# A change to a kernel

A Trainium2 kernel in raw Bass. Each change is traced through the code before it is run; then its result is given, and at the end why.

## The inputs

The reference program's inputs, by name, type and shape:

~~~text
x: float32 [8, 1, 224, 224]
L0_tok_W: float32 [256, 49]
L0_tok_b: float32 [256]
L0_tok_pos: float32 [1, 1024, 256]
L0_attn_w_qkv: float32 [768, 256]
L0_attn_b_qkv: float32 [768]
L0_attn_w_proj: float32 [256, 256]
L0_attn_b_proj: float32 [256]
L0_attn_scale: float32 []
L0_attn_riem_scale: float32 []
L0_attn_grassman_scale: float32 []
L0_attn_bn_gamma: float32 [24]
L0_attn_bn_beta: float32 [24]
L0_attn_bn_mean: float32 [24]
L0_attn_bn_var: float32 [24]
L0_attn_conv_w: float32 [8, 24]
L0_attn_conv_b: float32 [8]
L0_ffn_gamma: float32 [256]
L0_ffn_beta: float32 [256]
L0_ffn_Wr: float32 [256, 8]
L0_ffn_br: float32 [8]
L0_ffn_W1: float32 [8, 256, 512]
L0_ffn_b1: float32 [8, 512]
L0_ffn_W2: float32 [8, 512, 256]
L0_ffn_b2: float32 [8, 256]
~~~

## The kernel

This version passes the check below. Parts that the changes do not touch are left out, as marked.

~~~python
from contextlib import ExitStack
import concourse.bass as bass
from concourse import mybir
F32 = mybir.dt.float32
F16 = mybir.dt.float16
ALU = mybir.AluOpType
ACT = mybir.ActivationFunctionType
AX_X = mybir.AxisListType.X
ds = bass.ds
P = 128
B = 8
N = 1024
C = 256
H = 8
HD = C // H
NT = N // P
TILES = B * NT
CK = C // P
PD = 49
E = 8
F = 512
# ... lines 22 to 29 stand in the diff
    def __init__(self, sem, per=1, credit=0):
        self.sem, self.per, self.credit = sem, per, credit
    def start(self, eng):
        eng.sem_inc(self.sem, self.per * self.credit)
    def done(self, t):
        return (t + (1 + self.credit)) * self.per
    def freed(self, t, depth):
        assert depth <= self.credit
        return (t + (1 + self.credit - depth)) * self.per
class Maker:
    def __init__(self, nc, ctx, prefix):
        self.nc, self.ctx, self.prefix = nc, ctx, prefix
    def sb(self, name, shape, dt=F32):
        return self.ctx.enter_context(self.nc.sbuf_tensor(f"{self.prefix}_{name}", shape, dt))
    def ps(self, name, shape, dt=F32):
        return self.ctx.enter_context(self.nc.psum_tensor(f"{self.prefix}_{name}", shape, dt))
    def count(self, name, per=1, credit=0):
        return Count(self.ctx.enter_context(self.nc.semaphore(f"{self.prefix}_{name}")), per, credit)
def embed_and_project(nc, a, dr, hs):
    with ExitStack() as ctx:
# ... lines 50 to 81 left out
        weights = m.count("weights", 16 * 6)
# ... lines 83 to 111 left out
        block = ctx.enter_context(nc.Block())
# ... lines 113 to 119 left out
        def load_patches(eng, b, half):
            c = slice(half * N // 2, (half + 1) * N // 2)
            eng.dma_start(pat[:, c], a["pat"][b if isinstance(b, int) else ds(b, 1), :, c]).then_inc(pat_in[half].sem, 16)
        @block.sync
        def _(sp):
            load_patches(sp, 0, 0)
            load_patches(sp, 0, 1)
            sp.dma_start(tok_w[:], a["tok_w"]).then_inc(weights.sem, 16)
            sp.dma_start(pos_b[:], a["pos"]).then_inc(weights.sem, 16)
            sp.dma_start(tok_b[:], a["tok_b"]).then_inc(weights.sem, 16)
            sp.dma_start(w_qkv[:], a["w_qkv"]).then_inc(weights.sem, 16)
# ... lines 131 to 162 left out
        def _(pool):
            nc.gpsimd.memset(mhalf[:], -0.5).then_inc(half_ready.sem, 1)
            nc.gpsimd.memset(eps[:], EPS).then_inc(half_ready.sem, 1)
            pool.wait_ge(half_ready.sem, 2)
            with pool.Fori(0, TILES // 4) as quad:
                for t in range(4):
                    T = quad * 4 + t
                    pool.wait_ge(mv_done.sem, mv_done.done(T))
                    nc.gpsimd.tensor_tensor(veps[:, t:t + 1], mv[:, t, 1:2], eps[:], ALU.add).then_inc(ve_done.sem, 1)
                    pool.wait_ge(ve_done.sem, ve_done.done(T))
                    nc.gpsimd.tensor_tensor(rstd[:, t:t + 1], veps[:, t:t + 1], mhalf[:], ALU.pow).then_inc(rstd_done.sem, 1)
        @block.scalar
        def _(act):
# ... lines 176 to 189 left out
            def body(b, first, last):
                for t in range(NT):
                    if t in (0, 4) and not last:
                        act.wait_ge(tok_mm.sem, tok_mm.done(b * NT + t + 3))
                        load_patches(act, b + 1, t // 4)
                    if t < NT - 1 or not last:
                        z_t(*at(b, t + 1))
                    if t or not first:
                        qk_t(*at(b, t - 1))
                    if t == 0:
                        act.wait_ge(qk_done.sem, qk_done.done(b * NT))
                        act.wait_ge(top_store.sem, top_store.freed(b, 1))
                        nc.scalar.copy(top[:], qk[0:HD, 0, :]).then_inc(top_done.sem, 1)
# ... lines 203 to 206 left out
        def _(dve):
# ... lines 208 to 255 left out
            def body(b, first, last):
                for t in range(NT):
                    tail(*at(b, t))
                    if t < NT - 1 or not last:
                        z_low(*at(b, t + 1))
                    if t < NT - 2 or not last:
                        normed(*at(b, t + 2))
                    if t < NT - 3 or not last:
                        head(*at(b, t + 3))
                    if t or not first:
                        low_part(*at(b, t - 1))
# ... lines 267 to 275 left out
        def _(pe):
# ... lines 277 to 315 left out
            def body(b, first, last):
                for t in range(NT):
                    qkv(*at(b, t))
                    if t < NT - 1 or not last:
                        z_t(*at(b, t + 1))
                    if t or not first:
                        grams(*at(b, t - 1))
                    if t < NT - 4 or not last:
                        tokens(*at(b, t + 4))
# ... lines 325 to 330 left out
def orthonormal_operands(nc, a, dr):
    with ExitStack() as ctx:
# ... lines 333 to 349 left out
        rden = m.sb("rden", [P, HD])
# ... lines 351 to 357 left out
        ps = [m.ps(f"ps{k}", [P, 512]) for k in range(4)]
# ... lines 359 to 369 left out
        rden_done = m.count("rden_done")
        w_done = m.count("w_done")
        ot_done = m.count("ot_done")
# ... lines 373 to 379 left out
        rh_done = m.count("rh_done")
        rl_done = m.count("rl_done")
        mm = m.count("mm", credit=16)
# ... lines 383 to 385 left out
        block = ctx.enter_context(nc.Block())
        @block.sync
        def _(sp):
# ... lines 389 to 429 left out
        def _(pool):
# ... lines 431 to 455 left out
        def _(dve):
            lo_o.start(dve)
            dve.wait_ge(loaded.sem, loaded.done(0))
            for step in range(HD + LAG):
# ... lines 460 to 470 left out
                if n > 0:
                    dve.wait_ge(piv_done.sem, j + 1)
                    nc.vector.reciprocal(rpiv[:, j:j + 1], piv[:, j:j + 1]).then_inc(rpiv_done.sem, 1)
# ... lines 474 to 478 left out
                if n > 0:
                    dve.wait_ge(rpiv_done.sem, j + 1)
                    nc.vector.tensor_scalar(lcol[:, j, j + 1:HD], g[:, j, j + 1:HD], rpiv[:, j:j + 1], None,
                                            ALU.mult).then_inc(col_done.sem, 1)
                if i >= 0 and k > 0:
                    dve.wait_ge(rbeta_done.sem, i + 1)
                    nc.vector.scalar_tensor_tensor(den[:, i:i + 1], rbeta[:, i:i + 1], piv[:, i:i + 1], top[:, i, i:i + 1],
                                                   ALU.mult, ALU.subtract).then_inc(den_done.sem, 1)
                    nc.vector.scalar_tensor_tensor(w[:, 0:k], g[:, i, i + 1:HD], rbeta[:, i:i + 1], top[:, i, i + 1:HD],
                                                   ALU.mult, ALU.subtract).then_inc(w_done.sem, 1)
                if n > 0:
                    dve.wait_ge(col_done.sem, j + 1)
                    og = outer_g[:, 0:n * n].rearrange("p (i k) -> p i k", i=n)
                    nc.vector.tensor_tensor(og, lcol[:, j, j + 1:HD].unsqueeze(2).broadcast_to([P, n, n]),
                                            g[:, j:j + 1, j + 1:HD].broadcast_to([P, n, n]), ALU.mult).then_inc(og_done.sem, 1)
                if i >= 0 and k > 0:
                    dve.wait_ge(den_done.sem, i + 1)
                    nc.vector.reciprocal(rden[:, i:i + 1], den[:, i:i + 1]).then_inc(rden_done.sem, 1)
# ... lines 497 to 500 left out
                if i >= 0 and k > 0:
                    ot = outer_t[:, 0:k * k].rearrange("p (i k) -> p i k", i=k)
                    dve.wait_ge(rden_done.sem, i + 1)
                    dve.wait_ge(w_done.sem, i + 1)
                    nc.vector.scalar_tensor_tensor(ot, top[:, i + 1:HD, i:i + 1].broadcast_to([P, k, k]), rden[:, i:i + 1],
                                                   w[:, 0:k].unsqueeze(1).broadcast_to([P, k, k]), ALU.mult, ALU.mult
                                                   ).then_inc(ot_done.sem, 1)
                    dve.wait_ge(ot_done.sem, i + 1)
# ... lines 509 to 512 left out
            nc.vector.tensor_tensor(lt[:].rearrange("p k i -> p i k"), li[:], rbeta[:].unsqueeze(2).broadcast_to([P, HD, HD]),
                                    ALU.mult).then_inc(out_done.sem, 1)
            with dve.Fori(0, B // 2) as b2:
                for s in range(2):
                    b = b2 * 2 + s
                    dve.wait_ge(rt_in[s].sem, rt_in[s].done(b2))
                    dve.wait_ge(mm.sem, mm.done(8 * b - 1))
                    nc.vector.tensor_scalar(rt_hi[:], rt[:, s], GR, None, ALU.mult).then_inc(rh_done.sem, 1)
                    dve.wait_ge(rh_done.sem, rh_done.done(b))
                    nc.vector.scalar_tensor_tensor(rt_lo[:], rt[:, s], GR, rt_hi[:], ALU.mult, ALU.subtract
                                                   ).then_inc(rl_done.sem, 1)
# ... lines 524 to 531 left out
        def _(act):
            with act.Fori(0, B // 2) as b2:
                for s in range(2):
                    b = b2 * 2 + s
                    act.wait_ge(stores[s].sem, stores[s].freed(b2, 1))
                    for x in range(4):
                        for h in range(2):
                            act.wait_ge(mm.sem, mm.done(b * 8 + (2 * x + h)))
                            nc.scalar.copy(hi[:, s, x, h * 512:(h + 1) * 512], ps[(2 * x + h) % 4][:]).then_inc(hi_o.sem, 1)
        @block.tensor
        def _(pe):
            mm.start(pe)
            with pe.Fori(0, B // 2) as b2:
                for s in range(2):
                    b = b2 * 2 + s
                    pe.wait_ge(qt_in[s].sem, qt_in[s].done(b2))
                    pe.wait_ge(rl_done.sem, rl_done.done(b))
                    for x in range(4):
                        for h in range(2):
                            pe.wait_ge(lo_o.sem, lo_o.freed(b * 8 + (2 * x + h), 4))
                            c = slice(h * 512, (h + 1) * 512)
                            g = x % 2 * 2 + x // 2
                            for n, (r, part) in enumerate(((rt_hi, 0), (rt_hi, 1), (rt_lo, 0))):
                                last = pe.matmul(ps[(2 * x + h) % 4][:], r[:, g, :], qt[:, s, part, x, c], start=(n == 0), stop=(n == 2))
                            last.then_inc(mm.sem, 1)
def attention(nc, a, dr, hs):
    with ExitStack() as ctx:
        m = Maker(nc, ctx, "p3")
        NB = B * NT
        ident = m.sb("ident", [P, P])
        w_proj = m.sb("w_proj", [P, CK, C])
        b_proj = m.sb("b_proj", [P, 1, C])
        mix_w = m.sb("mix_w", [P, 3, H])
# ... lines 565 to 634 stand in the diff
            body(0, True, False)
            with eng.Fori(1, NB - 1) as blk:
                body(blk, False, False)
            body(NB - 1, False, True)
# ... lines 639 to 749 stand in the diff
                ins.then_inc(fold, 1)
                dve.wait_ge(fold, steps[0])
            dve.wait_ge(consts.sem, consts.done(0))
# ... lines 753 to 759 stand in the diff
            for n, w in ((2, 0), (3, 1)):
                link(nc.vector.tensor_tensor(cw[:, w], mix_w[:], coef[:, n].unsqueeze(2).broadcast_to([P, 3, H]), ALU.mult))
# ... lines 762 to 778 stand in the diff
            def shift(s, g):
                c = slice(g % 2, g % 2 + 1)
                dve.wait_ge(mx_done.sem, mx_done.done(2 * s + 1))
                nc.vector.tensor_scalar(mxc[:, c], mx[:, g % 2, 0:1], mx[:, g % 2, 1:2], const_x[:], ALU.max, ALU.add
# ... lines 783 to 927 stand in the diff
        NB = B * N // 512
        TB = 512 // P
        HT = F // P
        ident = m.sb("ident", [P, P])
        norm = m.sb("norm", [P, 2, CK])
        w_r = m.sb("w_r", [P, CK, E])
        b_r = m.sb("b_r", [P, E])
        b1 = m.sb("b1", [P, E, HT])
        b2 = m.sb("b2", [E, C])
        iota = m.sb("iota", [P, E])
        half = m.sb("half", [P, TB])
# ... lines 939 to 973 left out
        consts = m.count("consts", 16 * 7)
# ... lines 975 to 980 left out
        pool_set = m.count("pool_set")
# ... lines 982 to 1005 left out
        gh_done = m.count("gh_done", credit=4)
        gl_done = m.count("gl_done", credit=4)
# ... lines 1008 to 1011 left out
        block = ctx.enter_context(nc.Block())
        def blocks(eng, body):
            with eng.Fori(0, NB - 1) as blk:
                body(blk, False)
            body(NB - 1, True)
# ... lines 1017 to 1024 left out
        def _(sp):
# ... lines 1026 to 1032 left out
            def body(blk, last):
                if not last:
                    sp.wait_ge(acc_done.sem, acc_done.done(blk * YU + (TB - 1)))
                    sp.dma_start(hc[:], hs[:, ds(blk * TB + TB, TB), :]).then_inc(hc_in.sem, 16)
                sp.wait_ge(acc_done.sem, acc_done.done(blk * YU + (YU - 1)))
                sp.dma_start(out[ds(blk * TB, TB)].rearrange("t p c -> p t c"), o[:]).then_inc(stored.sem, 16)
# ... lines 1039 to 1041 left out
        def _(pool):
# ... lines 1043 to 1080 left out
        def _(act):
            gt_done.start(act)
            gh_done.start(act)
            def scaled(blk, c):
# ... lines 1085 to 1087 left out
                nc.scalar.activation(xf[:, c, :], ps_x[:], ACT.Identity, bias=norm[:, 1, c:c + 1],
                                     scale=norm[:, 0, c:c + 1]).then_inc(xf_done.sem, 1)
# ... lines 1090 to 1095 left out
            def high_part(blk):
                act.wait_ge(xf_done.sem, xf_done.done(2 * blk + 1))
                act.wait_ge(h_mm.sem, h_mm.freed(blk * (4 * E), 1))
                nc.scalar.copy(x_hi[:], xf[:]).then_inc(x_hi_done.sem, 1)
# ... lines 1100 to 1119 left out
            def body(blk, last):
                hidden(blk, 0)
                for e in range(E):
                    if e < E - 1:
                        hidden(blk, e + 1)
                    if not last and e in steps:
                        steps[e](blk + 1)
            blocks(act, body)
        @block.vector
        def _(dve):
# ... lines 1130 to 1158 left out
            def normalised(blk):
                hold(xt_mm, xt_mm.freed(2 * blk + 1, 2))
                centred(2 * blk + 1, z, xh, xh_done)
# ... lines 1162 to 1196 left out
            def low(blk, e):
# ... lines 1198 to 1226 left out
            def body(blk, last):
# ... lines 1228 to 1243 left out
        def _(pe):
# ... lines 1245 to 1269 left out
            def hidden(blk, e):
                if not isinstance(blk, int) or blk == 0:
                    wait_parts(pe, e)
                for t in range(HT):
                    u = blk * (4 * E) + (4 * e + t)
                    pe.wait_ge(gh_done.sem, gh_done.freed(u, 4))
# ... lines 1276 to 1282 left out
            def outputs(blk, e):
                for t in range(TB):
                    u = blk * YU + (4 * (e + 1) + t)
                    pe.wait_ge(acc_done.sem, acc_done.freed(u, 2))
# ... lines 1287 to 1290 left out
                    if t == 0:
                        pe.wait_ge(gl_done.sem, gl_done.done(blk * (4 * E) + (4 * e + 3)))
# ... lines 1293 to 1299 left out
            pe.wait_ge(consts.sem, consts.done(0))
            for k in sorted(steps):
                steps[k](0)
            def body(blk, last):
                pe.wait_ge(x_lo_done.sem, x_lo_done.done(blk))
                hidden(blk, 0)
                pe.wait_ge(gt_done.sem, gt_done.done(blk))
                outputs(blk, -1)
                for e in range(E):
                    if e < E - 1:
                        hidden(blk, e + 1)
                    outputs(blk, e)
                    if not last and e in steps:
                        steps[e](blk + 1)
            blocks(pe, body)
def program(nc, a, out):
    with ExitStack() as ctx:
# ... lines 1317 to 1325 left out
        dr = {
# ... lines 1327 to 1340 left out
def kernel(**inputs):
# ... lines 1342 to 1348 left out
    laid = {
        "pat": x,
        "tok_w": i["tok_W"].T,
        "pos": i["tok_pos"].reshape(NT, P, C).transpose(1, 0, 2),
        "tok_b": rows(i["tok_b"]),
        "w_qkv": i["attn_w_qkv"].T.reshape(CK, P, 3 * C).transpose(1, 0, 2),
        "b_qkv": rows(i["attn_b_qkv"]),
        "ident": np.eye(P, dtype=np.float32),
    }
    heads = [g * 4 + pr * 2 + hp for pr in range(2) for g in range(2) for hp in range(2)]
    kinds = lambda v: np.repeat(v.reshape(3, H)[:, heads].T, GS, axis=0)
    laid |= {
        "w_proj": i["attn_w_proj"].T.reshape(CK, P, C).transpose(1, 0, 2),
        "b_proj": rows(i["attn_b_proj"]).reshape(P, 1, C),
        "mix_w": np.repeat(i["attn_conv_w"].reshape(H, 3, H)[:, :, heads].transpose(2, 1, 0), GS, axis=0),
        "bn": np.stack([kinds(i["attn_bn_" + k]) for k in ("gamma", "beta", "mean", "var")]
# ... lines 1365 to 1370 stand in the diff
        "w_r": i["ffn_Wr"].reshape(CK, P, E).transpose(1, 0, 2),
        "b_r": rows(i["ffn_br"]),
        "b1": i["ffn_b1"].reshape(E, F // P, P).transpose(2, 0, 1),
        "b2": i["ffn_b2"],
        "iota": rows(np.arange(E, dtype=np.float32)),
        "w1": i["ffn_W1"].reshape(E, CK, P, F).transpose(2, 0, 1, 3).reshape(P, E, CK * F),
        "w2": i["ffn_W2"].reshape(E, F // P, P, C).transpose(2, 0, 1, 3).reshape(P, E, F // P * C),
    }
    nc = bacc.Bacc("TRN2", target_bir_lowering=False, num_devices=1)
    arrays, aps = {}, {}
    for name, v in laid.items():
        arrays[f"in_{name}"] = np.ascontiguousarray(v)
# ... lines 1383 to 1387 left out
~~~

## The check

Each version is built for the chip and then run in the instruction-level simulator with its race detector on. The run must end, and the outputs must be finite and agree with the reference within bounds. A version can fail by a data race, a semaphore race, a deadlock, NaN or inf, wrong values, a read of memory that it has not written, or a refusal by the build. The simulator fills memory that was never written with NaN and refuses most reads of bytes that still belong to an earlier tile. The race detector takes semaphore waits and drains, with what follows from them, as order. Queue order serves between TensorE's matmuls and transposes, except in the row-tile case below; on another engine it does not order a compute instruction's write after an earlier compute instruction's read, whatever the distance. It also counts as data races, when nothing orders them, two engines on one PSUM bank and 32-partition quadrant, reads included; two matmuls from different row tiles of one tiling mode into one bank and quadrant; and two Pool instructions in which different Q7 cores both read or both write the same 16 partitions, the cores being counted from each operand's start partition. A wait on an engine's compute instruction covers its earlier compute instructions. Most reads of SBUF or PSUM bytes last written under another tensor's name are refused, padding included.

## Change 1, to the kernel above

~~~diff
--- before.py
+++ after.py
@@ -22,8 +22,9 @@
 EPS = 1e-5
 WX = 64.0
 GR = 32.0
-MX = 16.0
+MX = 128.0
 DX = 1 / 8
+GX = 1 / 128
 GS = 16
 NG = P // GS
 class Count:
@@ -565,70 +566,74 @@
         bn = m.sb("bn", [P, 5, 3])
         mask = m.sb("mask", [P, GS])
         conv_b = m.sb("conv_b", [P, 1])
+        pick = m.sb("pick", [P, CK, P])
         half = m.sb("half", [P, 3])
         eps = m.sb("eps", [P, 3])
         ones = m.sb("ones", [P, 1])
-        one = m.sb("one", [P, 1], F16)
         coef = m.sb("coef", [P, 4, 3])
         cw = m.sb("cw", [P, 2, 3, H])
         mixer = m.sb("mixer", [P, 3, H, GS])
         shifter = m.sb("shifter", [P, 3, H, GS])
         const = m.sb("const", [P, 1])
+        const_x = m.sb("const_x", [P, 1])
+        mix_h = m.sb("mix_h", [P, 3, P], F16)
+        mix_l = m.sb("mix_l", [P, 3, P], F16)
         keys = m.sb("keys", [P, 2, 4, N], F16)
         v = m.sb("v", [P, NT, C])
-        q_in = m.sb("q_in", [P, 16, P], F16)
-        q_bd = m.sb("q_bd", [P, 16, NG, 2 * GS], F16)
-        mix_h = m.sb("mix_h", [P, 2, P], F16)
-        mix_l = m.sb("mix_l", [P, 2, P], F16)
-        const_x = m.sb("const_x", [P, 1])
-        s_h = m.sb("s_h", [P, 4, 2, 512], F16)
-        s_l = m.sb("s_l", [P, 4, 2, 512], F16)
-        s_dd = m.sb("s_dd", [P, 2, 512])
-        s_gg = m.sb("s_gg", [P, 4, 512])
+        q_bd = m.sb("q_bd", [P, 2, 16, 2, P // 2], F16)
+        s_h = m.sb("s_h", [P, 2, 3, 2, 512], F16)
+        s_l = m.sb("s_l", [P, 2, 3, 2, 512], F16)
+        dd = m.sb("dd", [P, 2, 512])
+        gg = m.sb("gg", [P, 2, 512])
         mx = m.sb("mx", [P, 2, 2])
         mxc = m.sb("mxc", [P, 2])
         bias = m.sb("bias", [P, 2])
         p = m.sb("p", [P, 2, N])
         pt = m.sb("pt", [P, NT, H, P])
-        sums = m.sb("sums", [P, 2, 2])
-        total = m.sb("total", [P, 2])
-        rden = m.sb("rden", [P, 2])
+        sums = m.sb("sums", [P, NG])
+        rden = m.sb("rden", [P, NG])
+        spread = m.sb("spread", [P, NG, GS])
+        rd = m.sb("rd", [P, CK, P])
         ot = m.sb("ot", [P, CK, P])
         delta = m.sb("delta", [P, 1, C])
         ps_d = m.ps("ps_d", [P, 2, 512])
-        ps_g = m.ps("ps_g", [P, 512])
+        ps_g = m.ps("ps_g", [P, 2, 512])
         ps_a = m.ps("ps_a", [P, 2, 512])
         ps_t = m.ps("ps_t", [P, NT, P])
-        ps_m = m.ps("ps_m", [P, 1, 512])
-        consts = m.count("consts", 16 * 7)
+        consts = m.count("consts", 16 * 8)
         set_up = m.count("set_up")
         pool_set = m.count("pool_set")
         fold = m.ctx.enter_context(nc.semaphore("p3_fold"))
         powed = m.count("powed")
-        k_in = {(kind, mh): m.count(f"k_in_{kind}{mh}", 64) for kind in range(2) for mh in range(2)}
+        shift_mm = m.count("shift_mm")
+        k_in = [m.count(f"k_in{kind}", 16 * 4) for kind in range(2)]
         v_in = m.count("v_in", 16)
-        qn_in = m.count("qn_in", 64)
-        qb_done = m.count("qb_done", credit=2)
-        d_mm = m.count("d_mm", credit=2 * NG)
-        g_mm = m.count("g_mm", credit=2 * NG)
-        mix_mm = m.count("mix_mm", credit=4)
-        tr_mm = m.count("tr_mm", credit=2)
-        pv_mm = m.count("pv_mm", credit=2)
+        q_in = [m.count(f"q_in{hf}", 16 * 4) for hf in range(2)]
+        d_mm = m.count("d_mm")
+        g_mm = m.count("g_mm")
+        mix_mm = m.count("mix_mm")
+        tr_mm = m.count("tr_mm")
+        pv_mm = m.count("pv_mm")
+        rd_mm = m.count("rd_mm")
         pj_mm = m.count("pj_mm")
-        dh_done = m.count("dh_done", 3)
-        dl_done = m.count("dl_done", credit=2)
-        gg_done = m.count("gg_done", credit=1)
-        dd_done = m.count("dd_done", credit=2)
+        dh_done = m.count("dh_done")
+        dd_done = m.count("dd_done")
+        gg_done = m.count("gg_done")
+        gh_done = m.count("gh_done")
+        dl_done = m.count("dl_done")
+        rh_done = m.count("rh_done")
+        rl_done = m.count("rl_done")
+        gl_done = m.count("gl_done")
         mx_done = m.count("mx_done")
         mxc_done = m.count("mxc_done")
         bias_done = m.count("bias_done")
-        p_done = m.count("p_done", credit=2)
-        total_done = m.count("total_done")
-        pt_done = m.count("pt_done", credit=1)
+        p_done = m.count("p_done")
+        pt_done = m.count("pt_done")
         rden_done = m.count("rden_done")
-        pn_done = m.count("pn_done")
-        otc_done = m.count("otc_done")
-        delta_done = m.count("delta_done", credit=1)
+        spread_done = m.count("spread_done")
+        rd_done = m.count("rd_done")
+        ot_done = m.count("ot_done")
+        delta_done = m.count("delta_done")
         h_done = m.count("h_done")
         block = ctx.enter_context(nc.Block())
         def blocks(eng, body):
@@ -639,111 +644,110 @@
         @block.sync
         def _(sp):
             for tile, name in ((ident, "ident"), (w_proj, "w_proj"), (b_proj, "b_proj"), (mix_w, "mix_w"), (bn, "bn"),
-                               (mask, "mask"), (conv_b, "conv_b")):
+                               (mask, "mask"), (conv_b, "conv_b"), (pick, "pick")):
                 sp.dma_start(tile[:], a[name]).then_inc(consts.sem, 16)
-            def queries(b, nb, blk):
-                col = sp.snap(nb * P) if not isinstance(nb, int) else nb * P
-                if blk is not None:
-                    sp.wait_ge(qb_done.sem, qb_done.done(2 * blk - 1))
+            def queries(b, nb, hf):
+                col = sp.snap(nb * P + hf * 64) if not isinstance(nb, int) else nb * P + hf * 64
                 for hp in range(2):
                     for dup in range(2):
                         r = hp * 64 + dup * HD
-                        sp.dma_start(q_in[r:r + HD], dr["queries"][ds(b, 1), hp * HD:(hp + 1) * HD, :, ds(col, P)]
-                                     ).then_inc(qn_in.sem, 16)
-            with sp.Fori(0, B) as b:
-                sp.wait_ge(qb_done.sem, qb_done.done(2 * NT * b - 1))
-                queries(b, 0, None)
-                for mh in range(2):
-                    for kind, sem in ((0, d_mm), (1, g_mm)):
-                        sp.wait_ge(sem.sem, sem.done(b * (2 * NG * NT) - 2 + mh))
-                        for hp in range(2):
-                            for part in range(2):
-                                r = hp * 64 + part * HD
-                                sp.dma_start(keys[r:r + HD, kind, :, mh * 512:(mh + 1) * 512],
-                                             dr["keys"][ds(b, 1), hp * HD:(hp + 1) * HD, kind, part, :, mh * 512:(mh + 1) * 512]
-                                             ).then_inc(k_in[kind, mh].sem, 16)
+                        sp.dma_start(q_bd[r:r + HD, hf, :, hp, :],
+                                     dr["queries"][ds(b, 1), hp * HD:(hp + 1) * HD, :, ds(col, 64)]
+                                     ).then_inc(q_in[hf].sem, 16)
+            def keys_of(b):
+                for kind in range(2):
+                    for hp in range(2):
+                        for part in range(2):
+                            r = hp * 64 + part * HD
+                            sp.dma_start(keys[r:r + HD, kind], dr["keys"][ds(b, 1), hp * HD:(hp + 1) * HD, kind, part]
+                                         ).then_inc(k_in[kind].sem, 16)
+            sp.wait_ge(pool_set.sem, 5)
+            queries(0, 0, 0)
+            keys_of(0)
+            queries(0, 0, 1)
+            sp.dma_start(v[:], dr["v"][ds(0, 1)]).then_inc(v_in.sem, 16)
+            def refill(b, nb, blk):
+                sp.wait_ge(g_mm.sem, g_mm.done(blk * NG - 5))
+                queries(b, nb, 0)
+                sp.wait_ge(g_mm.sem, g_mm.done(blk * NG - 1))
+                queries(b, nb, 1)
+            with sp.Fori(1, NT) as nb:
+                refill(0, nb, nb)
+            with sp.Fori(1, B) as b:
+                sp.wait_ge(g_mm.sem, g_mm.done(b * (NG * NT) - 5))
+                queries(b, 0, 0)
+                sp.wait_ge(g_mm.sem, g_mm.done(b * (NG * NT) - 1))
+                keys_of(b)
+                queries(b, 0, 1)
                 sp.wait_ge(pv_mm.sem, pv_mm.done(b * NT - 1))
                 sp.dma_start(v[:], dr["v"][ds(b, 1)]).then_inc(v_in.sem, 16)
                 with sp.Fori(1, NT) as nb:
-                    queries(b, nb, b * NT + nb)
+                    refill(b, nb, b * NT + nb)
         @block.gpsimd
         def _(pool):
-            qb_done.start(pool)
             nc.gpsimd.memset(q_bd[:], 0.0).then_inc(pool_set.sem, 1)
             nc.gpsimd.memset(half[:], -0.5).then_inc(pool_set.sem, 1)
             nc.gpsimd.memset(eps[:], EPS).then_inc(pool_set.sem, 1)
             nc.gpsimd.memset(ones[:], 1.0).then_inc(pool_set.sem, 1)
-            nc.gpsimd.memset(one[:], 1.0).then_inc(pool_set.sem, 1)
+            nc.gpsimd.memset(sums[:], 0.0).then_inc(pool_set.sem, 1)
             pool.wait_ge(pool_set.sem, 5)
             pool.wait_ge(consts.sem, consts.done(0))
             nc.gpsimd.tensor_tensor(coef[:, 0], bn[:, 3], eps[:], ALU.add).then_inc(powed.sem, 1)
             pool.wait_ge(powed.sem, 1)
             nc.gpsimd.tensor_tensor(coef[:, 1], coef[:, 0], half[:], ALU.pow).then_inc(powed.sem, 1)
-            pool.wait_ge(powed.sem, 2)
-            with pool.Fori(0, NB) as blk:
-                for hf in range(2):
-                    pool.wait_ge(qn_in.sem, qn_in.done(blk))
-                    pool.wait_ge(g_mm.sem, g_mm.freed(blk * (2 * NG) + (8 * hf + 7), 2 * NG))
-                    for hp in range(2):
-                        r = slice(hp * 64, hp * 64 + 64)
-                        src = q_in[r, :, hf * 64:hf * 64 + 64].rearrange("p x (g n) -> p x g n", g=4)
-                        last = nc.gpsimd.tensor_tensor(q_bd[r, :, 4 * hf:4 * hf + 4, hp * GS:(hp + 1) * GS], src, one[r].unsqueeze(2).unsqueeze(3).broadcast_to([64, 16, 4, GS]), ALU.mult)
-                    last.then_inc(qb_done.sem, 1)
-        @block.scalar
-        def _(act):
-            gg_done.start(act)
-            p_done.start(act)
-            def high_part(u, k):
-                act.wait_ge(d_mm.sem, d_mm.done(u))
-                act.wait_ge(mix_mm.sem, mix_mm.freed(u, 4))
-                nc.scalar.copy(s_h[:, k, 0, :], ps_d[:, k % 2, :]).then_inc(dh_done.sem, 1)
-            def squares(u, k):
-                act.wait_ge(dd_done.sem, dd_done.freed(u, 2))
-                nc.scalar.activation(s_dd[:, k % 2, :], ps_d[:, k % 2, :], ACT.Square, scale=DX).then_inc(dh_done.sem, 1)
-                nc.scalar.activation(s_h[:, k, 1, :], ps_d[:, k % 2, :], ACT.Square, scale=DX).then_inc(dh_done.sem, 1)
-            def grass(u, k):
-                act.wait_ge(g_mm.sem, g_mm.done(u))
-                act.wait_ge(mix_mm.sem, mix_mm.freed(u, 4))
-                nc.scalar.activation(s_gg[:, k, :], ps_g[:], ACT.Square).then_inc(gg_done.sem, 1)
-            def weights(s, g, mh):
-                if mh == 0:
-                    act.wait_ge(bias_done.sem, bias_done.done(s))
-                    act.wait_ge(tr_mm.sem, tr_mm.freed(s, 2))
-                nc.scalar.activation(p[:, g % 2, mh * 512:(mh + 1) * 512], ps_a[:, mh, :], ACT.Exp,
-                                     scale=1 / MX, bias=bias[:, g % 2:g % 2 + 1], accum_out=sums[:, g % 2, mh:mh + 1]
-                                     ).then_inc(p_done.sem, 1)
+            def low_parts(s, k, second):
+                pool.wait_ge(rh_done.sem, rh_done.done(s))
+                if second:
+                    pool.wait_ge(mix_mm.sem, mix_mm.done(2 * s - 3))
+                nc.gpsimd.tensor_tensor(s_l[:, k, 1], dd[:], s_h[:, k, 1], ALU.subtract).then_inc(rl_done.sem, 1)
+                pool.wait_ge(gh_done.sem, gh_done.done(s))
+                nc.gpsimd.tensor_tensor(s_l[:, k, 2], gg[:], s_h[:, k, 2], ALU.subtract).then_inc(gl_done.sem, 1)
             def body(blk, first, last):
                 for g in range(NG):
                     s = blk * NG + g
-                    more = not (last and g == NG - 1)
-                    k = 2 * ((g + 1) % 2)
-                    if more:
-                        high_part(2 * s + 2, k)
-                        squares(2 * s + 2, k)
-                        grass(2 * s + 2, k)
-                        high_part(2 * s + 3, k + 1)
-                    weights(s, g, 0)
-                    weights(s, g, 1)
-                    if more:
-                        squares(2 * s + 3, k + 1)
-                        grass(2 * s + 3, k + 1)
-                    if g == 2 and not first:
-                        outputs_t(blk - 1)
-            def outputs_t(blk):
-                act.wait_ge(pv_mm.sem, pv_mm.done(blk))
-                nc.scalar.copy(ot[:].rearrange("p c n -> p (c n)"), ps_m[:, 0, 0:CK * P]).then_inc(otc_done.sem, 1)
-            for u in range(2):
-                high_part(u, u)
-                squares(u, u)
-                grass(u, u)
+                    if not (last and g == NG - 1):
+                        low_parts(s + 1, (g + 1) % 2, g or not first)
+            low_parts(0, 0, False)
+            blocks(pool, body)
+        @block.scalar
+        def _(act):
+            def features(s, k, start, second):
+                act.wait_ge(d_mm.sem, d_mm.done(s))
+                if not start:
+                    act.wait_ge(rl_done.sem, rl_done.done(s - 1))
+                nc.scalar.activation(dd[:], ps_d[:], ACT.Square, scale=DX).then_inc(dd_done.sem, 1)
+                if second:
+                    act.wait_ge(mix_mm.sem, mix_mm.done(2 * s - 3))
+                nc.scalar.copy(s_h[:, k, 0], ps_d[:]).then_inc(dh_done.sem, 1)
+                act.wait_ge(g_mm.sem, g_mm.done(s))
+                nc.scalar.activation(s_h[:, k, 2], ps_g[:], ACT.Square, scale=GX).then_inc(gh_done.sem, 1)
+                if not start:
+                    act.wait_ge(gl_done.sem, gl_done.done(s - 1))
+                nc.scalar.activation(gg[:], ps_g[:], ACT.Square, scale=GX).then_inc(gg_done.sem, 1)
+            def weights(s, g, second, spread_of):
+                act.wait_ge(bias_done.sem, bias_done.done(s))
+                if second:
+                    act.wait_ge(tr_mm.sem, tr_mm.done(s - 2))
+                if spread_of is not None:
+                    act.wait_ge(rden_done.sem, rden_done.done(spread_of))
+                nc.scalar.activation(p[:, g % 2].rearrange("p (h n) -> p h n", h=2), ps_a[:], ACT.Exp, scale=1 / MX,
+                                     bias=bias[:, g % 2:g % 2 + 1], accum_out=sums[:, g:g + 1]).then_inc(p_done.sem, 1)
+            def denominators(blk):
+                act.wait_ge(rd_mm.sem, rd_mm.done(blk))
+                nc.scalar.copy(rd[:], ps_t[:, 4:6]).then_inc(rd_done.sem, 1)
+            def body(blk, first, last):
+                for g in range(NG):
+                    s = blk * NG + g
+                    if not (last and g == NG - 1):
+                        features(s + 1, (g + 1) % 2, False, g or not first)
+                    if g == 1 and not first:
+                        denominators(blk - 1)
+                    weights(s, g, g > 1 or not first, blk - 1 if g == 0 and not first else None)
+            features(0, 0, True, False)
             blocks(act, body)
-            outputs_t(NB - 1)
+            denominators(NB - 1)
         @block.vector
         def _(dve):
-            pt_done.start(dve)
-            delta_done.start(dve)
-            dl_done.start(dve)
-            dd_done.start(dve)
             steps = [0]
             def link(ins):
                 steps[0] += 1
@@ -753,7 +757,7 @@
             dve.wait_ge(powed.sem, 2)
             link(nc.vector.tensor_tensor(coef[:, 0], bn[:, 0], coef[:, 1], ALU.mult))
             link(nc.vector.tensor_tensor(coef[:, 2], coef[:, 0], bn[:, 4], ALU.mult))
-            for kind, by in enumerate((MX, MX / DX ** 2, MX / GR ** 4)):
+            for kind, by in enumerate((MX, MX / DX ** 2, MX / (GR ** 4 * GX ** 2))):
                 link(nc.vector.tensor_scalar(coef[:, 2, kind:kind + 1], coef[:, 2, kind:kind + 1], by, None, ALU.mult))
             link(nc.vector.tensor_tensor(coef[:, 3], bn[:, 2], coef[:, 0], ALU.mult))
             link(nc.vector.tensor_tensor(coef[:, 3], bn[:, 1], coef[:, 3], ALU.subtract))
@@ -762,17 +766,20 @@
                 for kind in range(3):
                     link(nc.vector.tensor_tensor((mixer, shifter)[w][:, kind], cw[:, w, kind].unsqueeze(2).broadcast_to([P, H, GS]),
                                                  mask[:].unsqueeze(1).broadcast_to([P, H, GS]), ALU.mult))
-            link(nc.vector.tensor_copy(mix_h[:], mixer[:, 0:2].rearrange("p k o n -> p k (o n)")))
-            nc.vector.tensor_tensor(mix_l[:], mixer[:, 0:2].rearrange("p k o n -> p k (o n)"), mix_h[:], ALU.subtract
+            link(nc.vector.tensor_copy(mix_h[:], mixer[:].rearrange("p k o n -> p k (o n)")))
+            nc.vector.tensor_tensor(mix_l[:], mixer[:].rearrange("p k o n -> p k (o n)"), mix_h[:], ALU.subtract
                                     ).then_inc(set_up.sem, 1)
-            dve.wait_ge(pv_mm.sem, 2)
-            link(nc.vector.tensor_tensor(const[:], ps_m[:, 0, 0:1], conv_b[:], ALU.add))
+            dve.wait_ge(shift_mm.sem, 1)
+            link(nc.vector.tensor_tensor(const[:], ps_t[:, 0, 0:1], conv_b[:], ALU.add))
             link(nc.vector.tensor_scalar(const_x[:], const[:], MX, None, ALU.mult))
-            def low_dots(u, k):
-                dve.wait_ge(dh_done.sem, dh_done.done(u))
-                nc.vector.tensor_tensor(s_l[:, k, 0, :], ps_d[:, k % 2, :], s_h[:, k, 0, :], ALU.subtract).then_inc(dl_done.sem, 1)
-            def low_squares(k):
-                nc.vector.tensor_tensor(s_l[:, k, 1, :], s_dd[:, k % 2, :], s_h[:, k, 1, :], ALU.subtract).then_inc(dd_done.sem, 1)
+            def low_dots(s, k):
+                dve.wait_ge(dh_done.sem, dh_done.done(s))
+                nc.vector.tensor_tensor(s_l[:, k, 0], ps_d[:], s_h[:, k, 0], ALU.subtract).then_inc(dl_done.sem, 1)
+            def high_squares(s, k, second):
+                dve.wait_ge(dd_done.sem, dd_done.done(s))
+                if second:
+                    dve.wait_ge(mix_mm.sem, mix_mm.done(2 * s - 3))
+                nc.vector.tensor_copy(s_h[:, k, 1], dd[:]).then_inc(rh_done.sem, 1)
             def maximum(s, g, mh):
                 dve.wait_ge(mix_mm.sem, mix_mm.done(2 * s + mh))
                 nc.vector.tensor_reduce(mx[:, g % 2, mh:mh + 1], ps_a[:, mh, :], AX_X, ALU.max).then_inc(mx_done.sem, 1)
@@ -783,145 +790,147 @@
                                         ).then_inc(mxc_done.sem, 1)
                 dve.wait_ge(mxc_done.sem, mxc_done.done(s))
                 nc.vector.tensor_scalar(bias[:, c], mxc[:, c], -1 / MX, const[:], ALU.mult, ALU.add).then_inc(bias_done.sem, 1)
-            def normalised(s, g):
-                c = slice(g % 2, g % 2 + 1)
-                dve.wait_ge(p_done.sem, p_done.done(2 * s + 1))
-                nc.vector.tensor_tensor(total[:, c], sums[:, g % 2, 0:1], sums[:, g % 2, 1:2], ALU.add).then_inc(total_done.sem, 1)
-                dve.wait_ge(total_done.sem, total_done.done(s))
-                nc.vector.reciprocal(rden[:, c], total[:, c]).then_inc(rden_done.sem, 1)
-                dve.wait_ge(rden_done.sem, rden_done.done(s))
-                nc.vector.tensor_scalar(p[:, g % 2, :], p[:, g % 2, :], rden[:, c], None, ALU.mult).then_inc(pn_done.sem, 1)
-            def weights_t(s, g, blk, first):
+            def denominators(blk, s):
+                dve.wait_ge(p_done.sem, p_done.done(s - 1))
+                nc.vector.reciprocal(rden[:], sums[:]).then_inc(rden_done.sem, 1)
+                dve.wait_ge(rden_done.sem, rden_done.done(blk))
+                nc.vector.tensor_tensor(spread[:], rden[:].unsqueeze(2).broadcast_to([P, NG, GS]),
+                                        mask[:].unsqueeze(1).broadcast_to([P, NG, GS]), ALU.mult).then_inc(spread_done.sem, 1)
+            def weights_t(s, g, blk):
                 dve.wait_ge(tr_mm.sem, tr_mm.done(s))
-                if g == 0 and not first:
+                if blk is not None:
                     dve.wait_ge(pv_mm.sem, pv_mm.done(blk - 1))
                 nc.vector.tensor_copy(pt[:, :, :, g * GS:(g + 1) * GS], ps_t[:].rearrange("p t (o n) -> p t o n", o=H)
                                       ).then_inc(pt_done.sem, 1)
+            def outputs(blk):
+                dve.wait_ge(rd_done.sem, rd_done.done(blk))
+                nc.vector.tensor_tensor(ot[:].rearrange("p c (f n i) -> p (c f) i n", f=2, n=GS),
+                                        ps_t[:, 0:2].rearrange("p c (f i n) -> p (c f) i n", f=2, n=GS),
+                                        rd[:].rearrange("p c (f i n) -> p (c f) i n", f=2, n=GS), ALU.mult).then_inc(ot_done.sem, 1)
             def residual(blk):
                 dve.wait_ge(pj_mm.sem, pj_mm.done(blk))
-                nc.vector.tensor_tensor(delta[:], ps_m[:, :, 0:C], b_proj[:], ALU.add).then_inc(delta_done.sem, 1)
+                nc.vector.tensor_tensor(delta[:].rearrange("p a (c n) -> p (a c) n", c=CK), ps_t[:, 4:6],
+                                        b_proj[:].rearrange("p a (c n) -> p (a c) n", c=CK), ALU.add).then_inc(delta_done.sem, 1)
                 dve.wait_ge(delta_done.sem, delta_done.done(blk))
                 nc.vector.tensor_tensor(hs[:, ds(blk, 1), :], hs[:, ds(blk, 1), :], delta[:], ALU.add).then_inc(h_done.sem, 1)
             def body(blk, first, last):
                 for g in range(NG):
                     s = blk * NG + g
                     more = not (last and g == NG - 1)
-                    k = 2 * ((g + 1) % 2)
+                    if more:
+                        high_squares(s + 1, (g + 1) % 2, g or not first)
+                    if g == 1 and not first:
+                        outputs(blk - 1)
+                    if g == 2 and not first:
+                        residual(blk - 1)
                     maximum(s, g, 0)
-                    if g or not first:
-                        normalised(s - 1, (g - 1) % NG)
                     if more:
-                        low_dots(2 * s + 2, k)
+                        low_dots(s + 1, (g + 1) % 2)
+                    if g == 0 and not first:
+                        denominators(blk - 1, s)
                     maximum(s, g, 1)
                     shift(s, g)
-                    if more:
-                        low_squares(k)
                     if g or not first:
-                        weights_t(s - 1, (g - 1) % NG, blk, first)
-                    if more:
-                        low_dots(2 * s + 3, k + 1)
-                        low_squares(k + 1)
-                    if g == 4 and not first:
-                        residual(blk - 1)
-            for u in range(2):
-                low_dots(u, u)
-                low_squares(u)
+                        weights_t(s - 1, (g - 1) % NG, blk if g == 1 and not first else None)
+            high_squares(0, 0, False)
+            low_dots(0, 0)
             blocks(dve, body)
-            normalised(NB * NG - 1, NG - 1)
-            weights_t(NB * NG - 1, NG - 1, NB - 1, False)
+            denominators(NB - 1, NB * NG)
+            weights_t(NB * NG - 1, NG - 1, None)
+            outputs(NB - 1)
             residual(NB - 1)
             dve.wait_ge(h_done.sem, h_done.done(NB - 1))
         @block.tensor
         def _(pe):
-            d_mm.start(pe)
-            g_mm.start(pe)
-            mix_mm.start(pe)
-            tr_mm.start(pe)
-            pe.sem_inc(pv_mm.sem, 1)
             pe.wait_ge(pool_set.sem, 5)
             pe.wait_ge(set_up.sem, 1)
             for kind in range(3):
-                last_mm = pe.matmul(ps_m[:, 0, 0:1], shifter[:, kind].rearrange("p o n -> p (o n)"), ones[:], start=(kind == 0),
+                last_mm = pe.matmul(ps_t[:, 0, 0:1], shifter[:, kind].rearrange("p o n -> p (o n)"), ones[:], start=(kind == 0),
                                     stop=(kind == 2))
-            last_mm.then_inc(pv_mm.sem, 1)
-            def scores(blk, g, mh, kind):
-                u = 2 * (blk * NG + g) + mh
+            last_mm.then_inc(shift_mm.sem, 1)
+            def scores(blk, g, start):
+                s = blk * NG + g
                 if g % 4 == 0:
-                    pe.wait_ge(qb_done.sem, qb_done.done(2 * blk + g // 4))
-                if g == 0:
-                    pe.wait_ge(k_in[kind, mh].sem, k_in[kind, mh].done(blk // NT))
-                if kind:
-                    pe.wait_ge(gg_done.sem, gg_done.freed(u, 1))
-                else:
-                    pe.wait_ge(dl_done.sem, dl_done.freed(u, 2))
-                ps = ps_g[:] if kind else ps_d[:, mh, :]
-                for part in range(2):
-                    for pair in range(4):
-                        last_mm = pe.matmul(ps[pair * 32:(pair + 1) * 32], q_bd[:, kind * 8 + part * 4 + pair, g, :],
-                                            keys[:, kind, pair, mh * 512:(mh + 1) * 512], start=(part == 0),
-                                            stop=(part == 1))
-                last_mm.then_inc((g_mm if kind else d_mm).sem, 1)
-            def mixed(s, g, mh):
-                u = 2 * s + mh
-                k = 2 * (g % 2) + mh
-                pe.wait_ge(p_done.sem, p_done.freed(u, 2))
-                for kind, low in enumerate((dl_done, dd_done)):
-                    pe.wait_ge(low.sem, low.done(u))
-                    pe.matmul(ps_a[:, mh, :], mix_h[:, kind], s_h[:, k, kind, :], start=(kind == 0), stop=False)
-                    pe.matmul(ps_a[:, mh, :], mix_h[:, kind], s_l[:, k, kind, :], start=False, stop=False)
-                    pe.matmul(ps_a[:, mh, :], mix_l[:, kind], s_h[:, k, kind, :], start=False, stop=False)
-                pe.wait_ge(gg_done.sem, gg_done.done(u))
-                pe.matmul(ps_a[:, mh, :], mixer[:, 2].rearrange("p o n -> p (o n)"), s_gg[:, k, :], start=False, stop=True
-                          ).then_inc(mix_mm.sem, 1)
-            def transposed(s, g):
-                pe.wait_ge(pn_done.sem, pn_done.done(s))
-                pe.wait_ge(pt_done.sem, pt_done.freed(s, 1))
+                    pe.wait_ge(q_in[g // 4].sem, q_in[g // 4].done(blk))
+                for kind, (ps, mm) in enumerate(((ps_d, d_mm), (ps_g, g_mm))):
+                    if g == 0:
+                        pe.wait_ge(k_in[kind].sem, k_in[kind].done(blk // NT))
+                    if not start:
+                        if kind:
+                            pe.wait_ge(gg_done.sem, gg_done.done(s - 1))
+                        else:
+                            pe.wait_ge(dl_done.sem, dl_done.done(s - 1))
+                    for mh in range(2):
+                        for part in range(2):
+                            for pair in range(4):
+                                last_mm = pe.matmul(ps[pair * 32:(pair + 1) * 32, mh],
+                                                    q_bd[:, g // 4, kind * 8 + part * 4 + pair].rearrange("p h m -> p (h m)")[:, g % 4::4],
+                                                    keys[:, kind, pair, mh * 512:(mh + 1) * 512], start=(part == 0),
+                                                    stop=(part == 1))
+                    last_mm.then_inc(mm.sem, 1)
+            def mixed(s, k, mh, start):
+                if mh == 0 and not start:
+                    pe.wait_ge(p_done.sem, p_done.done(s - 1))
+                for kind, low in enumerate((dl_done, rl_done, gl_done)):
+                    if mh == 0:
+                        pe.wait_ge(low.sem, low.done(s))
+                    pe.matmul(ps_a[:, mh], mix_h[:, kind], s_h[:, k, kind, mh], start=(kind == 0), stop=False)
+                    pe.matmul(ps_a[:, mh], mix_l[:, kind], s_h[:, k, kind, mh], start=False, stop=False)
+                    last_mm = pe.matmul(ps_a[:, mh], mix_h[:, kind], s_l[:, k, kind, mh], start=False, stop=(kind == 2))
+                last_mm.then_inc(mix_mm.sem, 1)
+            def transposed(s, g, second, blk):
+                pe.wait_ge(p_done.sem, p_done.done(s))
+                if second:
+                    pe.wait_ge(pt_done.sem, pt_done.done(s - 1))
+                if blk is not None and g == 0:
+                    pe.wait_ge(ot_done.sem, ot_done.done(blk - 1))
+                if blk is not None and g == 1:
+                    pe.wait_ge(delta_done.sem, delta_done.done(blk - 1))
                 for t in range(NT):
                     last_mm = pe.transpose(ps_t[:, t, :], p[:, g % 2, t * P:(t + 1) * P], ident[:])
                 last_mm.then_inc(tr_mm.sem, 1)
             def weighted(blk):
                 pe.wait_ge(pt_done.sem, pt_done.done(blk * NG + NG - 1))
                 pe.wait_ge(v_in.sem, v_in.done(blk // NT))
-                pe.wait_ge(delta_done.sem, delta_done.freed(blk, 1))
                 for t in range(NT):
                     for c in range(CK):
                         for o in range(4 * c, 4 * c + 4):
                             r = o % 4 * HD
-                            last_mm = pe.matmul(ps_m[r:r + HD, 0, c * P:(c + 1) * P], v[:, t, o * HD:(o + 1) * HD], pt[:, t, o, :],
+                            last_mm = pe.matmul(ps_t[r:r + HD, c], v[:, t, o * HD:(o + 1) * HD], pt[:, t, o, :],
                                                 start=(t == 0 and c == 0), stop=(t == NT - 1), skip_group_check=True)
                 last_mm.then_inc(pv_mm.sem, 1)
-            def projected(blk):
-                pe.wait_ge(otc_done.sem, otc_done.done(blk))
+                pe.wait_ge(spread_done.sem, spread_done.done(blk))
                 for c in range(CK):
-                    last_mm = pe.matmul(ps_m[:, 0, 0:C], ot[:, c, :], w_proj[:, c, :], start=(c == 0), stop=(c == CK - 1))
+                    last_mm = pe.matmul(ps_t[:, 4 + c], pick[:, c], spread[:].rearrange("p g n -> p (g n)"), start=(c == 0),
+                                        stop=True, skip_group_check=True)
+                last_mm.then_inc(rd_mm.sem, 1)
+            def projected(blk, s):
+                pe.wait_ge(ot_done.sem, ot_done.done(blk))
+                if s is not None:
+                    pe.wait_ge(pt_done.sem, pt_done.done(s))
+                for c in range(CK):
+                    last_mm = pe.matmul(ps_t[:, 4:6], ot[:, c, :], w_proj[:, c, :], start=(c == 0), stop=(c == CK - 1))
                 last_mm.then_inc(pj_mm.sem, 1)
             def body(blk, first, last):
                 for g in range(NG):
                     s = blk * NG + g
-                    ahead = (blk, g + 1) if g < NG - 1 else (blk + 1, 0)
-                    more = not (last and g == NG - 1)
-                    mixed(s, g, 0)
+                    start = first and g == 0
+                    mixed(s, g % 2, 0, start)
+                    mixed(s, g % 2, 1, start)
+                    if not start:
+                        transposed(s - 1, (g - 1) % NG, g > 1 or not first, None if first else blk)
+                    if not (last and g >= NG - 2):
+                        scores(*((blk, g + 2) if g < NG - 2 else (blk + 1, g + 2 - NG)), False)
+                    if g == 0 and not first:
+                        weighted(blk - 1)
                     if g == 1 and not first:
-                        weighted(blk - 1)
-                    if more:
-                        scores(*ahead, 0, 0)
-                    mixed(s, g, 1)
-                    if more:
-                        scores(*ahead, 0, 1)
-                        scores(*ahead, 1, 0)
-                    if g or not first:
-                        transposed(s - 1, (g - 1) % NG)
-                    if more:
-                        scores(*ahead, 1, 1)
-                    if g == 3 and not first:
-                        projected(blk - 1)
-            for mh in range(2):
-                for kind in range(2):
-                    scores(0, 0, mh, kind)
+                        projected(blk - 1, s - 1)
+            scores(0, 0, True)
+            scores(0, 1, False)
             blocks(pe, body)
-            transposed(NB * NG - 1, NG - 1)
+            transposed(NB * NG - 1, NG - 1, True, None)
             weighted(NB - 1)
-            projected(NB - 1)
+            projected(NB - 1, None)
 def experts(nc, a, hs, out):
     with ExitStack() as ctx:
         m = Maker(nc, ctx, "p4")
@@ -1365,6 +1374,7 @@
                        + [rows(np.stack([i["attn_scale"], i["attn_riem_scale"], i["attn_grassman_scale"]]))], axis=1),
         "mask": np.tile(np.eye(GS, dtype=np.float32), (H, 1)),
         "conv_b": np.repeat(i["attn_conv_b"], GS).reshape(P, 1),
+        "pick": np.repeat(np.eye(H, dtype=np.float32).repeat(GS, axis=0), HD, axis=1).reshape(P, CK, P),
     }
     laid |= {
         "norm": np.stack([i["ffn_gamma"].reshape(CK, P).T, i["ffn_beta"].reshape(CK, P).T], axis=1),
~~~

### Trace

1. Hunks in order.
 - Constants: MX becomes 128, GX = 1/128 is new.
 - Allocations: `pick`, `dd`, `gg`, `spread`, `rd` are new. `q_bd`, `s_h`, `s_l`, `sums`, `rden` are reshaped. `q_in`, `one`, `total` and `ps_m` go, and `ps_g` grows to two banks.
 - Counts: most credits vanish. `rh_done`, `rl_done`, `gh_done`, `gl_done`, `rd_mm`, `spread_done`, `ot_done`, `shift_mm` are new.
 - Sync: queries go straight into `q_bd`, and keys load per kind.
 - Pool: memsets, then `low_parts`.
 - Scalar: `features`, `weights`, `denominators`.
 - Vector: `high_squares`, `low_dots`, `denominators`, `outputs`, `residual`.
 - Tensor: whole-step `scores`, fp16 `mixed` for three kinds, and `weighted` with the `pick` matmul.
 - Host: the `pick` array.

2. Space. PSUM: `ps_d`, `ps_g`, `ps_a` and `ps_t` take 2 banks each, 8 in all. SBUF: the large tiles are `pt` 32768, `keys` 16384, `s_h` and `s_l` 24576, `v`, `q_bd` and `p` 24576, `dd` and `gg` 8192, about 120 KiB with the rest. A resident `hs` of 64 x 256 fp32 adds 64 KiB. About 185 KiB against 208 leaves room.

3. Scales. Kind 2 divides by GR^4 * GX^2 = 2^20 / 2^14 = 64, which undoes `scale=GX` inside Square. Kind 1 gets 128 * 64 = 8192 times small coefficients, and fp16 holds 65504; the coefficients themselves are not printed. `const_x`, `bias` and `scale=1 / MX` all use MX, so the softmax agrees.

4. Query order. `[:, g % 4::4]` over (h m) = 128 gives 32 columns: h, then queries 4i + g%4 of half g//4. `outputs` permutes `(f i n)` to `(f n i)` with f=2, i=4, n=16, which restores 64f + 4n + i. The `pick` matmul gives row col, column (g n): rden of head (128c+col)//32. The denominators line up with `ps_t[:, 0:2]`.

5. Sync. Does a query load overwrite a half still being read? `refill` waits `g_mm.done(blk * NG - 5)`, count 8blk-4, so the scores of g=0..3 of the previous block are complete. The second half waits 8blk. The first load follows `sp.wait_ge(pool_set.sem, 5)`, after the zero memset. Each `q_in[hf]` round starts after the earlier round was consumed, so no wait mixes rounds.

6. PSUM `ps_d`: Scalar reads it twice, then `dh_done`. Vector's `low_dots(s)` waits `dh_done.done(s)`, and PE's next scores wait `dl_done.done(s - 1)`. Scalar's following instructions read `ps_g`, other banks. `ps_g` is read by Scalar alone, and PE waits `gg_done`, the later of its two reads. `ps_a`: Scalar's Exp follows `bias_done`, hence both maxima, and `mixed(s)` waits `p_done.done(s - 1)`. These orders hold.

7. `ps_t` at a middle block. PE g=0: transposes of s-1, then `weighted(blk-1)` after `pt_done` for s-1, then the rd matmuls. PE g=1: transposes wait `ot_done.done(blk - 1)`, and ot itself waited `rd_done`, so both banks have been read. `projected` waits `pt_done.done(s - 1)`, and the g=2 transposes wait `delta_done`. The set-up column `ps_t[:, 0, 0:1]` is read before any bias, which precedes the first transpose through `p_done`. No cycle appears: Scalar's `denominators` sits after `features` at g=1, whose scores PE issued before `weighted`.

8. `sums`: Scalar at g=0 waits `rden_done`, so the old sums have been read. The memset is ordered through PE's `pool_set` wait and `d_mm`. `pt` rewrites begin after `pv_mm.done(blk - 1)`. Vector waits for its own `mxc_done` every step, so its reuse of `rden`, `spread` and `ot` is ordered.

9. `dd`. Scalar writes `dd` with `dd_done`. Vector's `high_squares` waits it and raises `rh_done`. Pool waits `rh_done.done(s)` before reading `dd` and `s_h[:, k, 1]`. Scalar's next write waits `rl_done.done(s - 1)`. Both directions are closed.

10. `gg`. Scalar's order is `nc.scalar.activation(s_h[:, k, 2], ps_g[:], ACT.Square, scale=GX).then_inc(gh_done.sem, 1)`, then for s>0 a wait on `gl_done.done(s - 1)`, then `nc.scalar.activation(gg[:], ...).then_inc(gg_done.sem, 1)`. Pool does `pool.wait_ge(gh_done.sem, gh_done.done(s))` and then subtracts from `gg[:]`. At s=0, `gh_done` reaches 1 when `s_h[:, 0, 2]` is written, while `gg` is written by the following instruction. Is there another route from gg(s) to Pool's read? Pool's other waits are `rh_done.done(s)`, which follows `dd_done(s)`, earlier on Scalar, and `mix_mm.done(2 * s - 3)`, which concerns s-2. `gg_done` is waited only by PE, in `scores` for s+1, and nothing Pool has waited on by then follows that. A wait on an engine's compute instruction covers its earlier compute instructions; gg is later. So the write of gg(s) and Pool's read for s are unordered.

11. A middle trip, s=9: Scalar waits `gl_done` = 9 (s=8 finished), then writes `gg`. Pool for s=9 waits `gh_done` = 10, reached before that write. The read may take the old or the new `gg`, so the fault recurs on every step.

12. How would it show? Pool first spends a 1024-element two-input subtraction on `s_l[:, k, 1]`, which the Trainium skill's GPSIMD page puts at about 2.6 cycles an element. Scalar's gg takes about one microsecond, so `gg` is often written by then. Values may come out right and an unwritten read is not certain, whereas the missing order holds on every schedule.

13. Remaining: `s_h` and `s_l` reuse waits `mix_mm.done(2 * s - 3)`, which is s-2 complete. At s=2 that is count 2. `low_dots` inherits the wait from `high_squares` earlier on Vector. `p` reuse waits `tr_mm.done(s - 2)`. These hold.

14. Weighing: one fault is found, Pool's read of `gg` after `gh_done` instead of after the write of `gg`. A stale or unwritten read is a possible consequence; the unordered pair is certain from the first step. The forecast is a data race on `gg` between Scalar's write and Pool's read.

Verdict before the run: it fails with a data race (chance of passing: 3 in 100).

### Result

The version failed with a data race.

~~~text
RaceCondition: Single-core race (core 0)
READ(p3_gg) without proper synchronization with prior op WRITE(p3_gg) which is Activation instruction #226, but this READ is only synchronized with Activation instructions through #225.
Prior Instruction I-4130 : ACT Activation out=[dt.float32@p3_gg_set:[[1024, 128], [1, 1024]]] in=[dt.float32@p3_ps_g_set:[[1024, 128], [1, 1024]], 0, 0.0078125, 0] func=ActivationFunctionType.Square  update:S[p3_gg_done]++1
Current Instruction I-3949 :  PL TensorTensor wait:S[p3_gh_done]>=1 out=[dt.float16@p3_s_l_set+2048:[[6144, 128], [1, 1024]]] in=[dt.float32@p3_gg_set:[[1024, 128], [1, 1024]], dt.float16@p3_s_h_set+2048:[[6144, 128], [1, 1024]]] op=AluOpType.subtract  update:S[p3_gl_done]++1
~~~

## Trying a fix

Step 10 found this pair: Pool's I-3949 waits only `p3_gh_done` >= 1, which covers Activation instructions through #225, while I-4130, #226, writes `p3_gg` and raises `p3_gg_done`. The repair has to make `low_parts` wait for that later count, which also covers `s_h[:, k, 2]`.

~~~diff
--- before.py
+++ after.py
@@ -701,5 +701,5 @@
                     pool.wait_ge(mix_mm.sem, mix_mm.done(2 * s - 3))
                 nc.gpsimd.tensor_tensor(s_l[:, k, 1], dd[:], s_h[:, k, 1], ALU.subtract).then_inc(rl_done.sem, 1)
-                pool.wait_ge(gh_done.sem, gh_done.done(s))
+                pool.wait_ge(gg_done.sem, gg_done.done(s))
                 nc.gpsimd.tensor_tensor(s_l[:, k, 2], gg[:], s_h[:, k, 2], ALU.subtract).then_inc(gl_done.sem, 1)
             def body(blk, first, last):
~~~

`gg_done.done(s)` follows both Scalar writes that the subtraction reads. Scalar's `gg` write for s waits only for Pool's `gl_done` of s-1, so the new wait closes no cycle, and `gh_done` merely loses its waiter. No space or count changes. The remaining risk is a second fault hidden behind this one, in the reuse of `ps_t` or in fp16 accuracy with the enlarged MX; the traced orders there hold, so passing is likely. Chance of passing: 85 in 100.

The patched version passed the check.

The pass confirms the missing order and that no second fault in the check lay behind it; the patched version was not run on a chip. The patch cures the fault and gives up no overlap that was safe. "waits only for Pool's `gl_done` of s-1" is false: `g_mm`, `d_mm`, `rl_done` and `mix_mm` waits stand before that write in `features`. No cycle follows, as the run ended.

## Why change 1 failed

The deciding rule is in the check: a wait on an engine's compute instruction covers its earlier compute instructions, not later ones. Before the change, `dh_done` counted 3 per unit and Vector waited for all three Scalar writes.

A chip could be harmed too: the Trainium skill's architecture page says engines synchronize only through semaphores. Pool could read `gg` half written or stale, and at s=0 before its first write. How often that happens is not run.

The trace in hindsight. The trace's forecast was right. Step 10 decided it. Recounted: `gh_done.done(9)` is 10 and `gl_done.done(8)` is 9, as step 11 has; `g_mm.done(blk * NG - 5)` is 8blk-4, as step 5 has. Step 12's "often written by then" was an estimate and is not run. Step 8's reason does not reach `spread` and `ot`: PE reads both, and a wait on `mxc_done` does not order Vector after PE. Their reuse is ordered all the same, for `spread` through `rd_mm` and `rd_done` in `outputs`, and for `ot` through `pj_mm` in `residual`. Step 2 took the size of `hs` from lines left out, and step 3 called the coefficients small although their values are not printed. The patched version leaves the orders of steps 5 to 9 and 13 as they were, and its pass settles them for the check.

To carry over. When one engine reads several results that another engine writes, check that the reader's waits, with what follows from them, cover the last of those writes. A wait on an earlier write does not cover a later one.
